# A change to a kernel

A Trainium2 kernel in raw Bass. Each change is traced through the code before it is run; then its result is given, and at the end why.

## The inputs

From the reference program:

~~~python
kernel_name = 'mk_xattn_ffn_d2_seqx_r8_1a2919'
~~~

The reference program's inputs, by name, type and shape:

~~~text
x: float32 [8, 128, 128]
ctx_1024: float32 [8, 120, 128]
mask_BxS2_bk0: bool [8, 120]
L0_xattn_Wv: float32 [8, 8]
L0_xattn_Wk: float32 [8, 8]
L0_xattn_Wq: float32 [8, 8]
L0_xattn_Wo: float32 [128, 128]
L0_xattn_bo: float32 [128]
L0_ffn_shared_up: float32 [2, 64, 128]
L0_ffn_shared_down: float32 [2, 128, 64]
L0_ffn_routed_up: float32 [16, 64, 128]
L0_ffn_routed_down: float32 [16, 128, 64]
L0_ffn_router_w: float32 [16, 128]
L1_xattn_Wq: float32 [128, 128]
L1_xattn_bq: float32 [128]
L1_xattn_Wk: float32 [128, 128]
L1_xattn_bk: float32 [128]
L1_xattn_Wv: float32 [128, 128]
L1_xattn_bv: float32 [128]
L1_xattn_Wo: float32 [128, 128]
L1_xattn_bo: float32 [128]
L1_ffn_q_node_w: float32 [15, 128]
L1_ffn_q_node_b: float32 [15]
L1_ffn_q_w1: float32 [16, 128, 64]
L1_ffn_q_b1: float32 [16, 64]
L1_ffn_q_w2: float32 [16, 64, 128]
L1_ffn_q_b2: float32 [16, 128]
L1_ffn_k_node_w: float32 [15, 128]
L1_ffn_k_node_b: float32 [15]
L1_ffn_k_w1: float32 [16, 128, 64]
L1_ffn_k_b1: float32 [16, 64]
L1_ffn_k_w2: float32 [16, 64, 128]
L1_ffn_k_b2: float32 [16, 128]
L1_ffn_v_node_w: float32 [15, 128]
L1_ffn_v_node_b: float32 [15]
L1_ffn_v_w1: float32 [16, 128, 64]
L1_ffn_v_b1: float32 [16, 64]
L1_ffn_v_w2: float32 [16, 64, 128]
L1_ffn_v_b2: float32 [16, 128]
~~~

## The kernel

This version passes the check below. Parts that the changes do not touch are left out, as marked.

~~~python
from contextlib import ExitStack
import concourse.bass as bass
from concourse import mybir
F32 = mybir.dt.float32
F32R = mybir.dt.float32r
F16 = mybir.dt.float16
BF16 = mybir.dt.bfloat16
U8 = mybir.dt.uint8
ALU = mybir.AluOpType
ACT = mybir.ActivationFunctionType
AX = mybir.AxisListType
B, T, D = 8, 128, 128
S2 = 120
HEADS, HD = 16, 8
BLOCKS, TILES = 4, 4
HALF = B // 2
NT = HALF * T
NK = HALF * S2
UNITS = B * TILES
VCOLS = 3 * HD + 1
EXPERTS, TOPK, PAIRS = 16, 4, 9
NETS, LEAVES, NODES, CHUNKS = 3, 16, 15, 8
UPB = NETS * CHUNKS
SEL = 64
EPS = 1e-5
SCALE = float(D) ** -0.5
NEG = -1e9
RING, LAG = 4, 2
CUTS, CUT = 6, 512
CUTS0, CUT0 = 3, 384
BIG = 2.0 ** 100
NORMS = ((0, 0), (0, 1), (1, 0), (1, 1), (2, 0), (3, 0), (2, 1), (3, 1))
C_ID, C_SX, C_BX, C_SK, C_BK, C_PART, C_LEAF, C_END = 0, 128, 129, 130, 131, 132, 135, 151
V_BK, V_BV, V_BQ, V_END = 0, 1, 2, 3
R_BO0, R_BO1, R_NB, R_END = 0, 128, 256, 256 + NETS * NODES
def build(nc: bass.Bass, x, ctx, ctxT, mask, consts, gsel, blockw, woT, up0, down0, router,
          attnw, cols, rows, w1, w2, nodew, leafb, out):
    stack = ExitStack()
    with stack:
        def sb(name, shape, dt=F32):
            return stack.enter_context(nc.sbuf_tensor(name, shape, dt))
        def sem(name):
            return stack.enter_context(nc.semaphore(name))
        bank = [stack.enter_context(nc.psum_tensor(f"bank{i}", [128, 512], F32)) for i in range(8)]
        TA, OUT = bank[0], bank[1]
        SC, SCT = (bank[2], bank[4]), (bank[3], bank[5])
        SIDE0, OTURN = bank[6], bank[7]
        UP, GATE, ACC = (bank[4], bank[5]), (bank[6], bank[3]), bank[7]
        FUP, FACC = bank[4:7], (bank[7], bank[3])
        TURN, SIDE, MIX = bank[0], bank[1], bank[2]
# ... lines 51 to 59 left out
        staged = sb("staged", [128, UPB * 128])
# ... lines 61 to 70 left out
        w2h, w2l = sb("w2h", [128, UPB * 128], F32R), sb("w2l", [128, UPB * 128], F32R)
# ... lines 72 to 87 left out
        acth, actl = ring[:, 0:RING, :], ring[:, RING:2 * RING, :]
# ... lines 89 to 107 left out
        rest = sb("rest", [T, HALF, EXPERTS])
        gate = sb("gate", [T, HALF, EXPERTS])
        gres = sb("gres", [T, HALF, EXPERTS])
        gparts = sb("gparts", [T, HALF, 3, EXPERTS], BF16)
        gT = sb("gT", [48, 2, NT], BF16)
        shared = sb("shared", [128, 8 * NT])
        gelu = shared[:, 0:2 * NT].rearrange("p (i t) -> p i t", i=2)
        gated = shared[:, 2 * NT:4 * NT].rearrange("p (i t) -> p i t", i=2)
        gsel_f32 = shared[0:48, 0:2 * NT].rearrange("p (c m) -> p c m", c=PAIRS - 1)
        maskf, kT1, vT1, cB = (shared[:, i * B * S2:(i + 1) * B * S2] for i in range(4))
        qkvT = shared[:, 0:NETS * NT].rearrange("p (n t) -> p n t", n=NETS)
        vnat = shared[:, NETS * NT:(NETS + 1) * NT].rearrange("p (b d) -> p b d", b=HALF)
        yT = sb("yT", [D, NT])
        mscale = sb("mscale", [128, B * S2])
# ... lines 122 to 145 left out
        s_w0, s_w1, s_w2 = sem("w0_loaded"), sem("w1_loaded"), sem("w2_loaded")
# ... lines 147 to 157 left out
        s_hi0, s_lo0, s_hi1, s_lo1, s_hi2, s_lo2 = (
            sem("w0_hi"), sem("w0_lo"), sem("w1_hi"), sem("w1_lo"), sem("w2_hi"), sem("w2_lo"))
# ... lines 160 to 163 left out
        s_up, s_gb, s_ge, s_ga, s_ah, s_al, s_dn = (
            sem("moe_up"), sem("gate_spread"), sem("gelu"), sem("gated"), sem("act_hi"), sem("act_lo"), sem("moe_down"))
# ... lines 166 to 177 left out
        def out_bank(b):
            return TA if b == B - 1 else OTURN
        block = stack.enter_context(nc.Block())
        @block.sync
        def _(sp):
# ... lines 183 to 186 left out
            sp.dma_start(ctx_sb[:, :, :], ctx.rearrange("b s d -> s b d")).then_inc(s_ctx, 16)
            sp.dma_start(staged[:, UP0], up0).then_inc(s_w0, 16)
            sp.dma_start(staged[:, DOWN0], down0).then_inc(s_w0, 16)
            sp.wait_ge(s_lo0, 2 * CUTS0)
            sp.dma_start(staged[:, :], w1).then_inc(s_w1, 16)
            sp.wait_ge(s_lo1, CUTS)
            sp.dma_start(staged[:, :], w2).then_inc(s_w2, 16)
            for b in range(B):
                sp.wait_ge(s_out, b + 1)
# ... lines 196 to 198 left out
        def _(pool):
            def reciprocal_deviation(k):
                pool.wait_ge(s_mv, k + 1)
                pool.tensor_scalar(vareps[:, k, :], meanvar[:, k, :, 1], EPS, None, ALU.add).then_inc(s_ve, 1)
                pool.wait_ge(s_ve, k + 1)
                pool.tensor_tensor(rstd[:, k, :], vareps[:, k, :], minushalf[:, :], ALU.pow).then_inc(s_rstd, 1)
            def prob_lo(n):
                pool.wait_ge(s_ph, n + 1)
                if n >= 3:
                    pool.wait_ge(s_pv, n - 2)
                pool.tensor_tensor(probl[:, n % 3, :], probT[:, n % 3, :], probh[:, n % 3, :], ALU.subtract).then_inc(s_pl, 1)
            def xlo(k):
                pool.wait_ge(s_xh, k + 1)
                pool.tensor_tensor(xl[:, k % 2, :], xnT[:, :], xh[:, k % 2, :].bitcast(F32), ALU.subtract).then_inc(s_xl, 1)
            def moe_lo(m):
                pool.wait_ge(s_ah, m + 1)
                if m >= RING:
                    pool.wait_ge(s_dn, m - RING + 1)
                src = gated if m % PAIRS else gelu
                pool.tensor_tensor(actl[:, m % RING, :], src[:, m % 2, :], acth[:, m % RING, :].bitcast(F32), ALU.subtract
                                   ).then_inc(s_al, 1)
            pool.memset(minushalf[:, :], -0.5).then_inc(s_memset, 1)
            pool.memset(vparts[:, :, :, 3 * HD:VCOLS], 1.0).then_inc(s_memset, 1)
            pool.memset(selrow[:, :, 3, :, :], 0.0).then_inc(s_selzero, 1)
            pool.wait_ge(s_memset, 1)
            reciprocal_deviation(0)
            pool.wait_ge(s_early, 16 * 4)
            pool.tensor_copy(idb[:, :], ident).then_inc(s_idb, 1)
            reciprocal_deviation(1)
            for n in range(UNITS):
                prob_lo(n)
                if n == 0:
                    pool.wait_ge(s_x, 16)
                    pool.wait_ge(s_mid, 16 * 6)
                    pool.tensor_tensor(xres[:, :, :], x0[:, :, :], rows_sb[:, None, R_BO0:R_BO0 + D].broadcast_to([T, B, D]),
                                       ALU.add).then_inc(s_xbo, 1)
                    pool.tensor_copy(gsel_sb[:, :, :], gsel_f32).then_inc(s_gsel, 1)
                if 4 <= n < 4 + 2 * CUTS0:
                    k = n - 4
                    lo, hi = (up0l, down0l)[k // CUTS0], (up0h, down0h)[k // CUTS0]
                    c = slice(k % CUTS0 * CUT0, (k % CUTS0 + 1) * CUT0)
                    pool.wait_ge(s_hi0, k + 1)
                    pool.tensor_tensor(lo[:, c], staged[:, k * CUT0:(k + 1) * CUT0], hi[:, c].bitcast(F32), ALU.subtract
                                       ).then_inc(s_lo0, 1)
                if 15 <= n < 15 + CUTS:
                    k = n - 15
                    pool.wait_ge(s_hi1, k + 1)
                    c = slice(k * CUT, (k + 1) * CUT)
                    pool.tensor_tensor(w1l[:, c], staged[:, c], w1h[:, c].bitcast(F32), ALU.subtract).then_inc(s_lo1, 1)
                if n == 22:
                    reciprocal_deviation(2)
                if n == 27:
                    xlo(0)
            for m in range(PAIRS):
                moe_lo(m)
                if m == 2:
                    reciprocal_deviation(3)
                if m == 4:
                    xlo(1)
            for m in range(PAIRS, 2 * PAIRS):
                moe_lo(m)
                if m == PAIRS + 1:
                    reciprocal_deviation(4)
            reciprocal_deviation(5)
            xlo(2)
            reciprocal_deviation(6)
            reciprocal_deviation(7)
            xlo(3)
        @block.scalar
        def _(act):
# ... lines 269 to 277 left out
            def sign_x(b):
                act.wait_ge(s_xraw, b + 1)
                if b:
                    act.wait_ge(s_xst, b)
                act.activation(usplit[:, 0, :], TA[:, :], ACT.Identity, scale=c_sb[:, C_SX:C_SX + 1]).then_inc(s_xsign, 1)
            def sign_k(b):
                act.wait_ge(s_kraw, b + 1)
                if b:
                    act.wait_ge(s_kst, b)
                act.activation(usplit[:, 1, 0:BLOCKS * S2], TA[:, 0:BLOCKS * S2], ACT.Identity, scale=c_sb[:, C_SK:C_SK + 1]
                               ).then_inc(s_ksign, 1)
            def value_part(k):
                act.wait_ge(s_ctx, 16)
                if k:
                    act.wait_ge(s_vp, 2)
                src = ctx_sb if k == 0 else shared[0:S2, 4 * NT:6 * NT].rearrange("s (b d) -> s b d", b=B)
                act.activation(vparts[:, :, :, k * HD:(k + 1) * HD].rearrange("s b h e -> s (b h) e"),
                               src[:, :, :].rearrange("s b (h e) -> s (b h) e", e=HD), ACT.Copy).then_inc(s_vp, 1)
            def exp_unit(n):
                act.wait_ge(s_sT, n + 1)
                if n >= 3:
                    act.wait_ge(s_pl, n - 2)
                act.activation(probT[:, n % 3, :], SCT[n % 2][0:S2, :], ACT.Exp, scale=SCALE).then_inc(s_p, 1)
            def prob_hi(n):
                act.wait_ge(s_p, n + 1)
                if n >= 3:
                    act.wait_ge(s_pv, n - 2)
                act.activation(probh[:, n % 3, :], probT[:, n % 3, :], ACT.Copy).then_inc(s_ph, 1)
            def turn_out(b):
                act.wait_ge(s_onp, b + 1)
                if b:
                    act.wait_ge(s_y0, b)
                act.activation(onT[:, :], out_bank(b)[:, 0:T], ACT.Copy).then_inc(s_onT, 1)
            def context_product(i):
                act.wait_ge(s_ck, i + 1)
                if i == 0:
                    act.wait_ge(s_gsel, 1)
                    act.wait_ge(s_vp, 4)
                dst, bias = [(kT1, V_BK), (vT1, V_BV), (aK, None), (cB, None)][i // 2]
                h = i % 2
                kw = {} if bias is None else {"bias": cols_sb[:, bias:bias + 1]}
                act.activation(dst[:, h * NK:(h + 1) * NK], SIDE0[:, 0:NK], ACT.Identity, **kw).then_inc(s_ckr, 1)
            def split_x(k):
                q = (0, 1, 3, 5)[k]
                act.wait_ge(s_xnT, q + 1)
                if k >= 2:
                    act.wait_ge(s_up, PAIRS * (k - 1))
                act.activation(xh[:, k % 2, :], xnT[:, :], ACT.Copy).then_inc(s_xh, 1)
            def exp_logits(h):
                act.wait_ge(s_lsh, h + 1)
                act.activation(lexp[:, :, :], lshift[:, :, :], ACT.Exp).then_inc(s_lex, 1)
            def w0_hi(k):
                if k == 0:
                    act.wait_ge(s_w0, 32)
                hi, c = (up0h, down0h)[k // CUTS0], slice(k % CUTS0 * CUT0, (k % CUTS0 + 1) * CUT0)
                act.activation(hi[:, c], staged[:, k * CUT0:(k + 1) * CUT0], ACT.Copy).then_inc(s_hi0, 1)
            def w1_hi(k):
                if k == 0:
                    act.wait_ge(s_w1, 16)
                c = slice(k * CUT, (k + 1) * CUT)
                act.activation(w1h[:, c], staged[:, c], ACT.Copy).then_inc(s_hi1, 1)
            sign_x(0)
            sign_k(0)
            value_part(0)
            value_part(1)
            for n in range(UNITS):
                b, p = divmod(n, TILES)
                if p == 0 and b >= 2:
# ... lines 346 to 350 left out
                if p == 1 and b + 1 < B:
                    sign_k(b + 1)
                if 2 <= n < 2 + 2 * CUTS0:
                    w0_hi(n - 2)
                if 14 <= n < 14 + CUTS:
                    w1_hi(n - 14)
                if 4 <= n < 12:
                    context_product(n - 4)
                if n == 26:
                    split_x(0)
                if n == 28:
                    exp_logits(0)
            turn_out(B - 2)
            def moe_hi(m):
                if m % PAIRS:
                    act.wait_ge(s_ga, m - m // PAIRS)
                else:
                    act.wait_ge(s_ge, m + 1)
                if m >= RING:
                    act.wait_ge(s_dn, m - RING + 1)
                src = gated if m % PAIRS else gelu
                act.activation(acth[:, m % RING, :], src[:, m % 2, :], ACT.Copy).then_inc(s_ah, 1)
            def moe_gelu(m):
                act.wait_ge(s_up, m + 1)
                if m == 0:
                    act.wait_ge(s_lb, 10)
                if m >= 2:
                    act.wait_ge(s_al, m - 1)
                act.activation(gelu[:, m % 2, :], UP[m % 2][:, :], ACT.Gelu).then_inc(s_ge, 1)
            def take_y(h):
                act.wait_ge(s_dn, PAIRS * (h + 1))
                if h:
                    act.wait_ge(s_yb, h)
                act.activation(yT[:, :], ACC[:, :], ACT.Copy).then_inc(s_yT, 1)
            def w2_hi(k):
                if k == 0:
                    act.wait_ge(s_w2, 16)
                c = slice(k * CUT, (k + 1) * CUT)
                act.activation(w2h[:, c], staged[:, c], ACT.Copy).then_inc(s_hi2, 1)
            def attn1_exp(h):
                act.wait_ge(s_am, 4 * h + 3)
                if h:
                    act.wait_ge(s_apT, h)
                for i in range(HALF):
                    act.activation(aexp[:, i, 0:S2], sc2[:, i * S2:(i + 1) * S2], ACT.Exp, bias=amax[:, i:i + 1],
                                   accum_out=asum[:, i:i + 1]).then_inc(s_ae, 1)
            def attn1_pT(h):
                act.wait_ge(s_apT, h + 1)
                if h:
                    act.wait_ge(s_av, h)
                act.activation(apT[0:S2, :, :].rearrange("p b t -> p (b t)"), TURN[0:S2, :], ACT.Copy).then_inc(s_aT, 1)
            def ffn_hi(m):
                act.wait_ge(s_fu, m + 1)
                if m >= RING:
                    act.wait_ge(s_fd, m - RING + 1)
                act.activation(acth[:, m % RING, :], FUP[m % 3][:, :], ACT.Relu).then_inc(s_fh, 1)
            def take_net(j):
                act.wait_ge(s_net, j + 1)
                if j == 3:
                    act.wait_ge(s_ds, 1)
                if j == 5:
                    act.wait_ge(s_vb, 1)
                act.activation(qkvT[:, j % 3, :], FACC[j % 2][:, :], ACT.Copy).then_inc(s_qkv, 1)
            def self_exp(h):
                act.wait_ge(s_dm, 2 * h + 2)
                for i in range(HALF):
                    act.activation(aexp[:, i, :], SIDE[:, i * T:(i + 1) * T], ACT.Exp, scale=SCALE, bias=amax[:, i:i + 1],
                                   accum_out=asum[:, i:i + 1]).then_inc(s_de, 1)
            def self_pT(h):
                act.wait_ge(s_dpT, h + 1)
                if h:
                    act.wait_ge(s_do, h)
                act.activation(apT[:, :, :].rearrange("p b t -> p (b t)"), TURN[:, :], ACT.Copy).then_inc(s_dT, 1)
            for c in range(PAIRS):
                moe_gelu(c)
                if c:
                    moe_hi(c - 1)
                if c == 1:
                    turn_out(B - 1)
                if c == 5:
                    split_x(1)
                if c == 7:
                    exp_logits(1)
            moe_hi(PAIRS - 1)
            for c in range(PAIRS):
                m = PAIRS + c
                moe_gelu(m)
                if c:
                    moe_hi(m - 1)
                if c == 1:
                    take_y(0)
                if c == 6:
                    attn1_exp(0)
            moe_hi(2 * PAIRS - 1)
            for k in range(CUTS):
                w2_hi(k)
            take_y(1)
            attn1_pT(0)
            split_x(2)
            for k in range(UPB):
                ffn_hi(k)
                if k >= CHUNKS and k % CHUNKS == 4:
                    take_net(k // CHUNKS - 1)
                if k == 9:
# ... lines 455 to 474 left out
        def _(dve):
            def ln_stats(k):
                l, h = NORMS[k]
                dve.wait_ge(*[(s_x, 16), (s_x1, HALF * (h + 1)), (s_x2, h + 1), (s_x3, HALF * (h + 1))][l])
                for i in range(HALF):
                    dve.bn_stats(stats[:, i, :], xs[l][:, HALF * h + i, :]).then_inc(s_stats, 1)
                dve.wait_ge(s_stats, HALF * (k + 1))
                for i in range(HALF):
                    last = dve.bn_aggr(meanvar[:, k, i, :], stats[:, i, :])
                last.then_inc(s_mv, 1)
            def normalize(k):
                l, h = NORMS[k]
                dve.wait_ge(s_rstd, k + 1)
                if k > 2:
                    dve.wait_ge(s_tp, k - 2)
                for i in range(HALF):
                    dve.tensor_scalar(xn[:, i, :], xs[l][:, HALF * h + i, :], meanvar[:, k, i, 0:1], rstd[:, k, i:i + 1],
                                      ALU.subtract, ALU.mult).then_inc(s_xn, 1)
            def take_xnT(q):
                dve.wait_ge(s_tp, q + 1)
                if q:
                    dve.wait_ge(*[(s_lg, 1), (s_lg, 2), (s_as, 1), (s_ns, 1), (s_as, 2)][q - 1])
                if q in (1, 2, 4):
                    dve.wait_ge(s_xl, {1: 1, 2: 2, 4: 3}[q])
                dve.tensor_copy(xnT[:, :], (SIDE0 if q == 0 else TURN)[:, :]).then_inc(s_xnT, 1)
# ... lines 500 to 507 left out
            def stack_x(b):
                dve.wait_ge(s_xsign, b + 1)
                if b >= 2:
                    dve.wait_ge(s_sT, 4 * b - 4)
                dve.scalar_tensor_tensor(xst[:, b % 2, :, :].rearrange("p j t -> p (j t)"), TA[:, :],
                                         c_sb[:, C_BX:C_BX + 1], usplit[:, 0, :].bitcast(F32), ALU.mult, ALU.add
                                         ).then_inc(s_xst, 1)
# ... lines 515 to 530 left out
            def max_unit(n):
                dve.wait_ge(s_sc, n + 1)
                if n >= 4:
                    dve.wait_ge(s_sT, n - 3)
                dve.tensor_reduce(negmax[:, n % 4, :], SC[n % 2][:, 0:BLOCKS * S2].rearrange("t (j k) -> t j k", k=S2),
                                  AX.X, ALU.max, negate=True).then_inc(s_nm, 1)
            def normalize_out(b):
                O = OUT[:, 0:HEADS * VCOLS].rearrange("t (h v) -> t h v", v=VCOLS)
                dve.wait_ge(s_pv, TILES * (b + 1))
                dve.reciprocal(rden[:, :], O[:, :, 3 * HD]).then_inc(s_rd, 1)
                dve.tensor_reduce(osum[:, :].rearrange("t (h e) -> t h e", e=HD),
                                  O[:, :, 0:3 * HD].rearrange("t h (s e) -> t h e s", s=3), AX.X, ALU.add).then_inc(s_rd, 1)
                dve.wait_ge(s_rd, 2 * b + 2)
                if b:
                    dve.wait_ge(s_onp, b)
                dve.tensor_tensor(onorm[:, :].rearrange("t (h e) -> t h e", e=HD), osum[:, :].rearrange("t (h e) -> t h e", e=HD),
                                  rden[:, :, None].broadcast_to([T, HEADS, HD]), ALU.mult).then_inc(s_on, 1)
            def add_x1(b):
                dve.wait_ge(s_y0, b + 1)
                dve.wait_ge(s_xbo, 1)
                dve.tensor_tensor(xres[:, b, :], out_bank(b)[:, D:2 * D], xres[:, b, :], ALU.add).then_inc(s_x1, 1)
            def mask_scale():
                dve.wait_ge(s_mid, 16 * 6)
                dve.wait_ge(s_gsel, 1)
                dve.tensor_scalar(mscale[:, :], mask_u8[:, :], SCALE, None, ALU.mult).then_inc(s_mk, 1)
            def mask_negative():
                dve.tensor_scalar(mneg, mask_u8[:, :], -NEG, NEG, ALU.mult, ALU.add).then_inc(s_mk, 1)
            def mask_bias_scale():
                dve.wait_ge(s_ckr, 8)
                dve.wait_ge(s_mk, 2)
                dve.tensor_tensor(cmask[:, :], cB, mscale[:, :], ALU.mult).then_inc(s_mk, 1)
            def mask_bias_add():
                dve.wait_ge(s_mk, 3)
                dve.tensor_tensor(cmask[:, :], cmask[:, :], mneg, ALU.add).then_inc(s_mk, 1)
            def take_vo(h):
                dve.wait_ge(s_ck, 9 + h)
                dve.tensor_tensor(vo[:, HALF * h:HALF * (h + 1), :], SIDE0[0:S2, :].rearrange("s (b d) -> s b d", d=D),
                                  rows_sb[0:S2, None, R_BO1:R_BO1 + D].broadcast_to([S2, HALF, D]), ALU.add).then_inc(s_vo, 1)
            def gate_start(h):
                L = (SIDE0 if h == 0 else MIX)[:, 0:HALF * EXPERTS].rearrange("t (b e) -> t b e", e=EXPERTS)
                dve.wait_ge(s_lg, h + 1)
                dve.tensor_reduce(lmax[:, :], L, AX.X, ALU.max).then_inc(s_gstep, 1)
                dve.wait_ge(s_gstep, 17 * h + 1)
                if h:
                    dve.wait_ge(s_lex, h)
                dve.tensor_tensor(lshift[:, :, :], L, lmax[:, :, None].broadcast_to([T, HALF, EXPERTS]), ALU.subtract
                                  ).then_inc(s_lsh, 1)
            def gate_step(h, step):
                g0 = 17 * h
                if step == 0:
                    softmax_sum(h, g0)
                if step == 1:
                    four_largest(g0)
                if step == 2:
                    gate_off_top(g0)
                if step == 3:
                    gate_in_parts(h, g0)
# ... lines 588 to 595 left out
            def four_largest(g0):
                dve.wait_ge(s_gstep, g0 + 4)
                for i in range(HALF):
                    dve.max(top8[:, i, :], probs[:, i, :]).then_inc(s_gstep, 1)
                dve.wait_ge(s_gstep, g0 + 8)
                dve.memset(top8[:, :, TOPK:8], -1.0).then_inc(s_gstep, 1)
            def gate_off_top(g0):
                dve.wait_ge(s_gstep, g0 + 9)
                for i in range(HALF):
                    dve.match_replace(rest[:, i, :], top8[:, i, :], probs[:, i, :], 0.0).then_inc(s_gstep, 1)
                dve.wait_ge(s_gstep, g0 + 13)
                dve.tensor_tensor(gate[:, :, :], probs[:, :, :], rest[:, :, :], ALU.subtract).then_inc(s_gstep, 1)
            def gate_in_parts(h, g0):
                dve.wait_ge(s_gstep, g0 + 14)
# ... lines 610 to 612 left out
                dve.wait_ge(s_gstep, g0 + 15)
                dve.tensor_tensor(gres[:, :, :], gate[:, :, :], gparts[:, :, 0, :], ALU.subtract).then_inc(s_gstep, 1)
                dve.wait_ge(s_gstep, g0 + 16)
                dve.tensor_copy(gparts[:, :, 1, :], gres[:, :, :]).then_inc(s_gstep, 1)
                dve.wait_ge(s_gstep, g0 + 17)
                dve.tensor_tensor(gparts[:, :, 2, :], gres[:, :, :], gparts[:, :, 1, :], ALU.subtract).then_inc(s_gp, 1)
            def take_gateT(h):
                dve.wait_ge(s_gTp, h + 1)
                dve.tensor_copy(gT[:, h, :], (SIDE0 if h == 0 else MIX)[0:48, :].bitcast(BF16)[:, 0:NT]).then_inc(s_gT, 1)
            def moe_gated(m):
                r = m - m // PAIRS - 1
                dve.wait_ge(s_ge, m + 1)
                dve.wait_ge(s_gb, r + 1)
                if m >= 2:
                    dve.wait_ge(s_al, m - 1)
                dve.tensor_tensor(gated[:, m % 2, :], gelu[:, m % 2, :], GATE[r % 2][:, :], ALU.mult).then_inc(s_ga, 1)
            def add_x2(h):
                dve.wait_ge(s_yb, h + 1)
                half = xres[:, HALF * h:HALF * (h + 1), :].rearrange("t b d -> t (b d)")
                dve.tensor_tensor(half, TURN[:, :], half, ALU.add).then_inc(s_x2, 1)
            def attn1_mask(h):
                dve.wait_ge(s_as, h + 1)
                dve.wait_ge(s_mk, 4)
                dve.tensor_tensor(sc1, SIDE[:, 0:NK], mscale[:, h * NK:(h + 1) * NK], ALU.mult).then_inc(s_am, 1)
                dve.wait_ge(s_am, 4 * h + 1)
                if h:
                    dve.wait_ge(s_ae, HALF * h)
                dve.tensor_tensor(sc2[:, :], sc1, cmask[:, h * NK:(h + 1) * NK], ALU.add).then_inc(s_am, 1)
                dve.wait_ge(s_am, 4 * h + 2)
                dve.tensor_reduce(amax[:, :], sc2[:, :].rearrange("t (b k) -> t b k", k=S2), AX.X, ALU.max, negate=True
                                  ).then_inc(s_am, 1)
            def add_x3(h):
                dve.wait_ge(s_ae, HALF * (h + 1))
                dve.reciprocal(arec[:, :], asum[:, :]).then_inc(s_am, 1)
                dve.wait_ge(s_am, 4 * h + 4)
                dve.wait_ge(s_av, h + 1)
                for i in range(HALF):
                    b = HALF * h + i
                    dve.scalar_tensor_tensor(xres[:, b, :], MIX[:, i * T:(i + 1) * T], arec[:, i:i + 1], xres[:, b, :],
                                             ALU.mult, ALU.add).then_inc(s_x3, 1)
            def leaf_part(k):
                if k == 0:
# ... lines 655 to 657 left out
                src = sres[:, :, :] if k else leafb_sb[:, :, :]
                dve.tensor_copy(spart[:, k, :, :], src).then_inc(s_lb, 1)
                dve.wait_ge(s_lb, 2 * k + 1)
                dve.tensor_tensor(spart[:, 2, :, :] if k else sres[:, :, :], src, spart[:, k, :, :], ALU.subtract).then_inc(s_lb, 1)
            def leaf_merge(k):
                part = spart[:, k, :, :].rearrange("p a n -> p (a n)")
# ... lines 664 to 666 left out
                if k == 0:
                    dve.tensor_scalar(merged, part, take, None, ALU.mult).then_inc(s_lb, 1)
                else:
                    dve.scalar_tensor_tensor(merged, part, take, merged, ALU.mult, ALU.add).then_inc(s_lb, 1)
            def leaf_down():
                dve.wait_ge(s_lb, 7)
                dve.tensor_copy(ldown[:, :, :], scomb[:, :, 64:192]).then_inc(s_lb, 1)
            def leaf_up(a):
                dve.tensor_tensor(lup[:, a, :, :], scomb[:, a, None, 0:64].broadcast_to([128, LEAVES, 64]),
                                  c_sb[:, C_LEAF:C_LEAF + LEAVES, None].broadcast_to([128, LEAVES, 64]), ALU.mult
                                  ).then_inc(s_lb, 1)
            def w2_lo(k):
                dve.wait_ge(s_hi2, k + 1)
                c = slice(k * CUT, (k + 1) * CUT)
                dve.tensor_tensor(w2l[:, c], staged[:, c], w2h[:, c].bitcast(F32), ALU.subtract).then_inc(s_lo2, 1)
            def route(h):
                t0 = 11 * h
                dve.wait_ge(s_ns, h + 1)
                dve.tensor_tensor(nscore[:, :, :], SIDE[:, 0:HALF * NETS * NODES].rearrange("t (b n) -> t b n", b=HALF),
                                  rows_sb[:, None, R_NB:R_NB + NETS * NODES].broadcast_to([T, HALF, NETS * NODES]), ALU.add
                                  ).then_inc(s_tree, 1)
                dve.wait_ge(s_tree, t0 + 1)
                dve.tensor_scalar(right[:, :, :].rearrange("t g n -> t (g n)"), nscore[:, :, :].rearrange("t b n -> t (b n)"),
                                  0.0, None, ALU.is_ge).then_inc(s_tree, 1)
                dve.wait_ge(s_tree, t0 + 2)
                dve.tensor_copy(lev[1][:, :, 1], right[:, :, 0]).then_inc(s_tree, 1)
                dve.tensor_scalar(lev[1][:, :, 0], right[:, :, 0], -1.0, 1.0, ALU.mult, ALU.add).then_inc(s_tree, 1)
                for d in range(1, 4):
                    n = 2 ** d
                    dve.wait_ge(s_tree, t0 + 2 + 2 * d)
                    kids = lev[d + 1][:, :, :].rearrange("t g (n two) -> t g n two", two=2)
                    dve.tensor_tensor(kids[:, :, :, 1], lev[d][:, :, :], right[:, :, n - 1:2 * n - 1], ALU.mult).then_inc(s_tree, 1)
                    dve.wait_ge(s_tree, t0 + 3 + 2 * d)
                    dve.tensor_tensor(kids[:, :, :, 0], lev[d][:, :, :], kids[:, :, :, 1], ALU.subtract).then_inc(s_tree, 1)
                dve.wait_ge(s_tree, t0 + 10)
                leaf = lev[4][:, :, :].rearrange("t (b n) l -> t b n l", b=HALF)
                if h:
                    dve.wait_ge(s_selp, h)
                dve.tensor_scalar(selrow[:, :, 0:3, 0, :], leaf, -1.0, 1.0, ALU.mult, ALU.add).then_inc(s_tree, 1)
                for s in (1, 2, 3):
                    last = dve.tensor_copy(selrow[:, :, 0:3, s, :], leaf)
                last.then_inc(s_selrow, 1)
            def take_selT(h):
                dve.wait_ge(s_selp, h + 1)
                dve.tensor_copy(selT[:, h, :, :], SIDE[:, :].bitcast(BF16).rearrange("p (a t) -> p a t", a=2)).then_inc(s_selT, 1)
            def ffn_lo(m):
                dve.wait_ge(s_fh, m + 1)
                if m >= RING:
                    dve.wait_ge(s_fd, m - RING + 1)
                dve.scalar_tensor_tensor(actl[:, m % RING, :], FUP[m % 3][:, :], 0.0, acth[:, m % RING, :].bitcast(F32),
                                         ALU.max, ALU.subtract).then_inc(s_fl, 1)
            def self_v(h):
                dve.wait_ge(s_vb, h + 1)
                if h:
                    dve.wait_ge(s_do, h)
                dve.tensor_copy(vnat[:, :, :].rearrange("t b d -> t (b d)"), TURN[:, :]).then_inc(s_vn, 1)
            def self_max(h):
                dve.wait_ge(s_ds, h + 1)
                dve.tensor_reduce(dmax[:, :], SIDE[:, :].rearrange("t (b k) -> t b k", k=T), AX.X, ALU.max).then_inc(s_dm, 1)
                dve.wait_ge(s_dm, 2 * h + 1)
                dve.tensor_scalar(amax[:, :], dmax[:, :], -SCALE, None, ALU.mult).then_inc(s_dm, 1)
            def self_rec(h):
                dve.wait_ge(s_de, HALF * (h + 1))
                dve.reciprocal(arec[:, :], asum[:, :]).then_inc(s_dr, 1)
# ... lines 731 to 790 left out
                    gate_start(0)
                if n >= 29:
                    gate_step(0, n - 29)
            add_x1(B - 2)
            gate_step(0, 3)
            take_gateT(0)
            for c in range(PAIRS):
                if c:
                    moe_gated(c)
                if c == 0:
                    normalize_out(B - 1)
                if c == 2:
                    add_x1(B - 1)
                    ln_stats(3)
                if c == 3:
                    normalize(3)
                if c == 4:
                    take_xnT(1)
                if c == 6:
                    gate_start(1)
                if c == 8:
                    for step in range(4):
                        gate_step(1, step)
            take_gateT(1)
            for c in range(PAIRS):
                if c:
                    moe_gated(PAIRS + c)
                if c == 2:
                    add_x2(0)
                    ln_stats(4)
                if c == 4:
                    normalize(4)
                    take_xnT(2)
                if c == 5:
                    attn1_mask(0)
            for k in range(CUTS):
                w2_lo(k)
            add_x3(0)
            ln_stats(5)
            normalize(5)
            take_xnT(3)
            route(0)
            take_selT(0)
# ... lines 834 to 872 left out
        def _(pe):
            def split_product(dst, w, x_, w_cols, first, last):
                (wh, wl), (x_hi, x_lo) = w, x_
                pe.matmul(dst, wl[:, w_cols], x_hi, start=first, stop=False)
                pe.matmul(dst, wh[:, w_cols], x_lo, start=False, stop=False)
                return pe.matmul(dst, wh[:, w_cols], x_hi, start=False, stop=last)
# ... lines 879 to 893 left out
            def keys(p, j, b):
                return kst[32 * p:32 * p + 32, b % 2, j, :]
            def queries(p, j, b):
                return xst[32 * p:32 * p + 32, b % 2, j, :]
# ... lines 898 to 919 left out
            def values(n):
                b, p = divmod(n, TILES)
                pe.wait_ge(s_ph, n + 1)
                pe.wait_ge(s_pl, n + 1)
                if n == 0:
                    pe.wait_ge(s_vp, 4)
                    pe.wait_ge(s_memset, 2)
                    pe.wait_ge(s_cvo, 1)
                if p == 0 and b:
                    pe.wait_ge(s_rd, 2 * b)
                for j in range(BLOCKS):
                    h = BLOCKS * j + p
                    dst = OUT[:, h * VCOLS:(h + 1) * VCOLS]
                    pe.matmul(dst, probl[:, n % 3, j * T:(j + 1) * T], vparts[:, b, h, :], start=True, stop=False)
                    last = pe.matmul(dst, probh[:, n % 3, j * T:(j + 1) * T], vparts[:, b, h, :], start=False, stop=True)
                last.then_inc(s_pv, 1)
            def turn_out(b):
                pe.wait_ge(s_on, b + 1)
                if b == B - 1:
                    pe.wait_ge(s_kst, B)
                elif b:
                    pe.wait_ge(s_x1, b)
                pe.transpose(out_bank(b)[:, 0:T], onorm[:, :], ident).then_inc(s_onp, 1)
            def project_out(b):
                pe.wait_ge(s_onT, b + 1)
                pe.matmul(out_bank(b)[:, D:2 * D], onT[:, :], cvo[:, :], start=True, stop=True).then_inc(s_y0, 1)
            def context_product(i):
                h = i % 2
                if i:
                    pe.wait_ge(s_ckr, i)
                lhsT, rhs = [(attnw_sb[:, 1, :], ctxT_sb), (attnw_sb[:, 2, :], ctxT_sb), (attnw_sb[:, 0, :], kT1),
                             (cols_sb[:, V_BQ:V_BQ + 1].broadcast_to([128, 128]), kT1)][i // 2]
                pe.matmul(SIDE0[:, 0:NK], lhsT, rhs[:, h * NK:(h + 1) * NK], start=True, stop=True).then_inc(s_ck, 1)
# ... lines 953 to 961 left out
            def turn_xn(q):
                pe.wait_ge(s_xn, HALF * (q + 1))
                pe.wait_ge(*[(s_vo, 2), (s_x1, B), (s_xnT, 2), (s_aT, 1), (s_xnT, 4), (s_aT, 2)][q])
                for i in range(HALF):
                    last = pe.transpose((SIDE0 if q == 0 else TURN)[:, i * T:(i + 1) * T], xn[:, i, :], ident)
                last.then_inc(s_tp, 1)
            def logits(h):
                pe.wait_ge(s_xnT, h + 1)
                for i in range(HALF):
                    last = pe.matmul((SIDE0 if h == 0 else MIX)[:, i * EXPERTS:(i + 1) * EXPERTS], xnT[:, i * T:(i + 1) * T],
                                     router_sb[:, :], start=True, stop=True)
                last.then_inc(s_lg, 1)
            def gateT(h):
                pe.wait_ge(s_gp, h + 1)
                for i in range(HALF):
                    last = pe.transpose((SIDE0 if h == 0 else MIX)[0:48, :].bitcast(BF16)[:, i * T:(i + 1) * T],
                                        gparts[:, i, :, :].rearrange("t s e -> t (s e)"), idb[:, :])
                last.then_inc(s_gTp, 1)
            def moe_up(m):
                h, c = divmod(m, PAIRS)
                if c == 0:
                    pe.wait_ge(s_xl, h + 1)
                if m >= 2:
                    pe.wait_ge(s_ge, m - 1)
                split_product(UP[m % 2][:, :], (up0h, up0l), (xh[:, h, :], xl[:, h, :]), slice(c * 128, (c + 1) * 128), True, True
                              ).then_inc(s_up, 1)
            def moe_gate(m):
                r = m - m // PAIRS - 1
                if m % PAIRS == 1:
                    pe.wait_ge(s_gT, m // PAIRS + 1)
                if r >= 2:
                    pe.wait_ge(s_ga, r - 1)
                pe.matmul(GATE[r % 2][:, :], gsel_sb[:, m % PAIRS - 1, :], gT[:, m // PAIRS, :], start=True, stop=True
                          ).then_inc(s_gb, 1)
            def moe_down(m):
                h, c = divmod(m, PAIRS)
                pe.wait_ge(s_al, m + 1)
                if c == 0:
                    pe.wait_ge(*((s_yT, h) if h else (s_x1, B - 1)))
                split_product(ACC[:, :], (down0h, down0l), (acth[:, m % RING, :], actl[:, m % RING, :]),
                              slice(c * 128, (c + 1) * 128), c == 0, c == PAIRS - 1).then_inc(s_dn, 1)
            def turn_y(h):
                pe.wait_ge(s_yT, h + 1)
                pe.wait_ge(s_xnT, 2 * h + 2)
                for i in range(HALF):
                    last = pe.transpose(TURN[:, i * T:(i + 1) * T], yT[:, i * T:(i + 1) * T], ident)
                last.then_inc(s_yb, 1)
            def attn1_scores(h):
                pe.wait_ge(s_xnT, 3 + 2 * h)
                if h:
                    pe.wait_ge(s_selT, 1)
                for i in range(HALF):
                    b = HALF * h + i
                    last = pe.matmul(SIDE[:, i * S2:(i + 1) * S2], xnT[:, i * T:(i + 1) * T], aK[:, b * S2:(b + 1) * S2],
                                     start=True, stop=True)
                last.then_inc(s_as, 1)
            def attn1_pT(h):
                pe.wait_ge(s_ae, HALF * (h + 1))
                for i in range(HALF):
                    last = pe.transpose(TURN[0:S2, i * T:(i + 1) * T], aexp[:, i, 0:S2], ident)
                last.then_inc(s_apT, 1)
            def attn1_values(h):
                pe.wait_ge(s_aT, h + 1)
                pe.wait_ge(*((s_x3, HALF * h) if h else (s_gT, 2)))
                for i in range(HALF):
                    b = HALF * h + i
                    last = pe.matmul(MIX[:, i * T:(i + 1) * T], apT[0:S2, i, :], vo[:, b, :], start=True, stop=True)
                last.then_inc(s_av, 1)
            def node_scores(h):
                pe.wait_ge(s_xnT, 4 + 2 * h)
                pe.wait_ge(s_late, 32)
                pe.wait_ge(s_am, 4 * h + 1)
                for i in range(HALF):
                    last = pe.matmul(SIDE[:, i * NETS * NODES:(i + 1) * NETS * NODES], xnT[:, i * T:(i + 1) * T],
                                     nodew_sb[:, :], start=True, stop=True)
                last.then_inc(s_ns, 1)
# ... lines 1038 to 1045 left out
            def net_rows(net):
                return slice(SEL * (net % 2), SEL * (net % 2) + SEL), net // 2
# ... lines 1048 to 1081 left out
            def self_turn_v(h):
                pe.wait_ge(s_qkv, NETS * (h + 1))
                pe.wait_ge(*((s_dT, 2) if h else (s_xnT, 6)))
                for i in range(HALF):
                    last = pe.transpose(TURN[:, i * T:(i + 1) * T], qkvT[:, 2, i * T:(i + 1) * T], ident)
                last.then_inc(s_vb, 1)
# ... lines 1088 to 1094 left out
            def self_pT(h):
                pe.wait_ge(s_de, HALF * (h + 1))
                pe.wait_ge(s_vn, 1)
                for i in range(HALF):
                    last = pe.transpose(TURN[:, i * T:(i + 1) * T], aexp[:, i, :], ident)
                last.then_inc(s_dpT, 1)
            def self_values(h):
                pe.wait_ge(s_dT, h + 1)
                pe.wait_ge(s_vn, h + 1)
                pe.wait_ge(*((s_out, HALF) if h else (s_x3, B)))
                for i in range(HALF):
                    last = pe.matmul(MIX[:, i * T:(i + 1) * T], apT[:, i, :], vnat[:, i, :], start=True, stop=True)
                last.then_inc(s_do, 1)
# ... lines 1108 to 1137 left out
                if n == 26:
                    logits(0)
            project_out(B - 2)
            pe.wait_ge(s_lo0, 2 * CUTS0)
            pe.wait_ge(s_nm, UNITS)
            pe.wait_ge(s_p, UNITS)
            for c in range(PAIRS + LAG):
                if c < PAIRS:
                    moe_up(c)
                    if c == 1:
                        gateT(0)
                    if c:
                        moe_gate(c)
                if c < 2:
                    values(UNITS - 2 + c)
                if c == 2:
                    turn_out(B - 1)
                if c == 3:
                    project_out(B - 1)
                if c == 5:
                    turn_xn(1)
                if c == 6:
                    logits(1)
                if c == 10:
                    gateT(1)
                if c >= LAG:
                    moe_down(c - LAG)
            for c in range(PAIRS + LAG):
                m = PAIRS + c
                if c < PAIRS:
                    moe_up(m)
                    if c == 1:
                        turn_y(0)
                    if c:
                        moe_gate(m)
                if c >= LAG:
                    moe_down(m - LAG)
                if c == 4:
                    turn_xn(2)
                if c == 5:
                    attn1_scores(0)
                if c == 8:
                    attn1_pT(0)
                if c == 10:
                    attn1_values(0)
            turn_xn(3)
            node_scores(0)
            turn_sel(0)
            for k in range(UPB + LAG):
                if k == 2:
# ... lines 1188 to 1279 left out
def kernel(**inputs):
# ... lines 1281 to 1286 left out
    for name, a in _layout(inputs).items():
        arrays[f"in_{name}_dram"] = a
        args.append(nc.dram_tensor(f"in_{name}_dram", a.shape, _mybir.dt.from_np(a.dtype), kind="ExternalInput").ap())
    args.append(nc.dram_tensor("out_0_dram", (B, T, D), _mybir.dt.from_np(_np.dtype("float32")), kind="ExternalOutput").ap())
# ... lines 1291 to 1294 left out
~~~

## The check

Each version is built for the chip and then run in the instruction-level simulator with its race detector on. The run must end, and the outputs must be finite and agree with the reference within bounds. A version can fail by a data race, a semaphore race, a deadlock, NaN or inf, wrong values, a read of memory that it has not written, or a refusal by the build. The simulator fills memory that was never written with NaN and refuses most reads of bytes that still belong to an earlier tile.

## Change 1, to the kernel above

~~~diff
--- before.py
+++ after.py
@@ -25,7 +25,8 @@
 EPS = 1e-5
 SCALE = float(D) ** -0.5
 NEG = -1e9
-RING, LAG = 4, 2
+RING = 4
+LAG0, LAG = 3, 2
 CUTS, CUT = 6, 512
 CUTS0, CUT0 = 3, 384
 BIG = 2.0 ** 100
@@ -111,8 +112,8 @@
         gparts = sb("gparts", [T, HALF, 3, EXPERTS], BF16)
         gT = sb("gT", [48, 2, NT], BF16)
         shared = sb("shared", [128, 8 * NT])
-        gelu = shared[:, 0:2 * NT].rearrange("p (i t) -> p i t", i=2)
-        gated = shared[:, 2 * NT:4 * NT].rearrange("p (i t) -> p i t", i=2)
+        gated = shared[:, 0:RING * NT].rearrange("p (i t) -> p i t", i=RING)
+        gelu = shared[:, 6 * NT:8 * NT].rearrange("p (i t) -> p i t", i=2)
         gsel_f32 = shared[0:48, 0:2 * NT].rearrange("p (c m) -> p c m", c=PAIRS - 1)
         maskf, kT1, vT1, cB = (shared[:, i * B * S2:(i + 1) * B * S2] for i in range(4))
         qkvT = shared[:, 0:NETS * NT].rearrange("p (n t) -> p n t", n=NETS)
@@ -214,9 +215,13 @@
                 pool.wait_ge(s_ah, m + 1)
                 if m >= RING:
                     pool.wait_ge(s_dn, m - RING + 1)
-                src = gated if m % PAIRS else gelu
-                pool.tensor_tensor(actl[:, m % RING, :], src[:, m % 2, :], acth[:, m % RING, :].bitcast(F32), ALU.subtract
+                src = gated[:, m % RING, :] if m % PAIRS else gelu[:, m % 2, :]
+                pool.tensor_tensor(actl[:, m % RING, :], src, acth[:, m % RING, :].bitcast(F32), ALU.subtract
                                    ).then_inc(s_al, 1)
+            def w2_lo(k):
+                pool.wait_ge(s_hi2, k + 1)
+                c = slice(k * CUT, (k + 1) * CUT)
+                pool.tensor_tensor(w2l[:, c], staged[:, c], w2h[:, c].bitcast(F32), ALU.subtract).then_inc(s_lo2, 1)
             pool.memset(minushalf[:, :], -0.5).then_inc(s_memset, 1)
             pool.memset(vparts[:, :, :, 3 * HD:VCOLS], 1.0).then_inc(s_memset, 1)
             pool.memset(selrow[:, :, 3, :, :], 0.0).then_inc(s_selzero, 1)
@@ -245,19 +250,20 @@
                     pool.wait_ge(s_hi1, k + 1)
                     c = slice(k * CUT, (k + 1) * CUT)
                     pool.tensor_tensor(w1l[:, c], staged[:, c], w1h[:, c].bitcast(F32), ALU.subtract).then_inc(s_lo1, 1)
+                if 27 <= n < 27 + CUTS:
+                    w2_lo(n - 27)
                 if n == 22:
                     reciprocal_deviation(2)
                 if n == 27:
                     xlo(0)
-            for m in range(PAIRS):
+            w2_lo(CUTS - 1)
+            for m in range(2 * PAIRS):
                 moe_lo(m)
                 if m == 2:
                     reciprocal_deviation(3)
                 if m == 4:
                     xlo(1)
-            for m in range(PAIRS, 2 * PAIRS):
-                moe_lo(m)
-                if m == PAIRS + 1:
+                if m == PAIRS + 4:
                     reciprocal_deviation(4)
             reciprocal_deviation(5)
             xlo(2)
@@ -336,6 +342,11 @@
                     act.wait_ge(s_w1, 16)
                 c = slice(k * CUT, (k + 1) * CUT)
                 act.activation(w1h[:, c], staged[:, c], ACT.Copy).then_inc(s_hi1, 1)
+            def w2_hi(k):
+                if k == 0:
+                    act.wait_ge(s_w2, 16)
+                c = slice(k * CUT, (k + 1) * CUT)
+                act.activation(w2h[:, c], staged[:, c], ACT.Copy).then_inc(s_hi2, 1)
             sign_x(0)
             sign_k(0)
             value_part(0)
@@ -354,6 +365,8 @@
                     w0_hi(n - 2)
                 if 14 <= n < 14 + CUTS:
                     w1_hi(n - 14)
+                if 26 <= n < 26 + CUTS:
+                    w2_hi(n - 26)
                 if 4 <= n < 12:
                     context_product(n - 4)
                 if n == 26:
@@ -368,13 +381,15 @@
                     act.wait_ge(s_ge, m + 1)
                 if m >= RING:
                     act.wait_ge(s_dn, m - RING + 1)
-                src = gated if m % PAIRS else gelu
-                act.activation(acth[:, m % RING, :], src[:, m % 2, :], ACT.Copy).then_inc(s_ah, 1)
+                src = gated[:, m % RING, :] if m % PAIRS else gelu[:, m % 2, :]
+                act.activation(acth[:, m % RING, :], src, ACT.Copy).then_inc(s_ah, 1)
             def moe_gelu(m):
                 act.wait_ge(s_up, m + 1)
                 if m == 0:
                     act.wait_ge(s_lb, 10)
-                if m >= 2:
+                if m >= 2 and (m - 2) % PAIRS:
+                    act.wait_ge(s_ga, m - 2 - (m - 2) // PAIRS)
+                elif m >= 2:
                     act.wait_ge(s_al, m - 1)
                 act.activation(gelu[:, m % 2, :], UP[m % 2][:, :], ACT.Gelu).then_inc(s_ge, 1)
             def take_y(h):
@@ -382,11 +397,6 @@
                 if h:
                     act.wait_ge(s_yb, h)
                 act.activation(yT[:, :], ACC[:, :], ACT.Copy).then_inc(s_yT, 1)
-            def w2_hi(k):
-                if k == 0:
-                    act.wait_ge(s_w2, 16)
-                c = slice(k * CUT, (k + 1) * CUT)
-                act.activation(w2h[:, c], staged[:, c], ACT.Copy).then_inc(s_hi2, 1)
             def attn1_exp(h):
                 act.wait_ge(s_am, 4 * h + 3)
                 if h:
@@ -421,31 +431,22 @@
                 if h:
                     act.wait_ge(s_do, h)
                 act.activation(apT[:, :, :].rearrange("p b t -> p (b t)"), TURN[:, :], ACT.Copy).then_inc(s_dT, 1)
-            for c in range(PAIRS):
-                moe_gelu(c)
-                if c:
-                    moe_hi(c - 1)
-                if c == 1:
+            for m in range(2 * PAIRS):
+                moe_gelu(m)
+                if m:
+                    moe_hi(m - 1)
+                if m == 1:
                     turn_out(B - 1)
-                if c == 5:
+                if m == 5:
                     split_x(1)
-                if c == 7:
+                if m == 7:
                     exp_logits(1)
-            moe_hi(PAIRS - 1)
-            for c in range(PAIRS):
-                m = PAIRS + c
-                moe_gelu(m)
-                if c:
-                    moe_hi(m - 1)
-                if c == 1:
+                if m == PAIRS + 3:
                     take_y(0)
-                if c == 6:
-                    attn1_exp(0)
             moe_hi(2 * PAIRS - 1)
-            for k in range(CUTS):
-                w2_hi(k)
+            attn1_exp(0)
+            attn1_pT(0)
             take_y(1)
-            attn1_pT(0)
             split_x(2)
             for k in range(UPB):
                 ffn_hi(k)
@@ -623,9 +624,9 @@
                 r = m - m // PAIRS - 1
                 dve.wait_ge(s_ge, m + 1)
                 dve.wait_ge(s_gb, r + 1)
-                if m >= 2:
-                    dve.wait_ge(s_al, m - 1)
-                dve.tensor_tensor(gated[:, m % 2, :], gelu[:, m % 2, :], GATE[r % 2][:, :], ALU.mult).then_inc(s_ga, 1)
+                if m >= RING:
+                    dve.wait_ge(s_al, m - RING + 1)
+                dve.tensor_tensor(gated[:, m % RING, :], gelu[:, m % 2, :], GATE[r % 2][:, :], ALU.mult).then_inc(s_ga, 1)
             def add_x2(h):
                 dve.wait_ge(s_yb, h + 1)
                 half = xres[:, HALF * h:HALF * (h + 1), :].rearrange("t b d -> t (b d)")
@@ -675,10 +676,6 @@
                 dve.tensor_tensor(lup[:, a, :, :], scomb[:, a, None, 0:64].broadcast_to([128, LEAVES, 64]),
                                   c_sb[:, C_LEAF:C_LEAF + LEAVES, None].broadcast_to([128, LEAVES, 64]), ALU.mult
                                   ).then_inc(s_lb, 1)
-            def w2_lo(k):
-                dve.wait_ge(s_hi2, k + 1)
-                c = slice(k * CUT, (k + 1) * CUT)
-                dve.tensor_tensor(w2l[:, c], staged[:, c], w2h[:, c].bitcast(F32), ALU.subtract).then_inc(s_lo2, 1)
             def route(h):
                 t0 = 11 * h
                 dve.wait_ge(s_ns, h + 1)
@@ -794,37 +791,33 @@
             add_x1(B - 2)
             gate_step(0, 3)
             take_gateT(0)
-            for c in range(PAIRS):
-                if c:
-                    moe_gated(c)
-                if c == 0:
+            for m in range(2 * PAIRS):
+                if m % PAIRS:
+                    moe_gated(m)
+                if m == 0:
                     normalize_out(B - 1)
-                if c == 2:
+                if m == 2:
                     add_x1(B - 1)
                     ln_stats(3)
-                if c == 3:
+                if m == 3:
                     normalize(3)
-                if c == 4:
+                if m == 4:
                     take_xnT(1)
-                if c == 6:
+                if m == 6:
                     gate_start(1)
-                if c == 8:
+                if m == PAIRS - 1:
                     for step in range(4):
                         gate_step(1, step)
-            take_gateT(1)
-            for c in range(PAIRS):
-                if c:
-                    moe_gated(PAIRS + c)
-                if c == 2:
+                if m == PAIRS:
+                    take_gateT(1)
+                if m == PAIRS + 4:
                     add_x2(0)
                     ln_stats(4)
-                if c == 4:
+                if m == PAIRS + 6:
                     normalize(4)
+                if m == PAIRS + 7:
                     take_xnT(2)
-                if c == 5:
-                    attn1_mask(0)
-            for k in range(CUTS):
-                w2_lo(k)
+            attn1_mask(0)
             add_x3(0)
             ln_stats(5)
             normalize(5)
@@ -1141,44 +1134,36 @@
             pe.wait_ge(s_lo0, 2 * CUTS0)
             pe.wait_ge(s_nm, UNITS)
             pe.wait_ge(s_p, UNITS)
-            for c in range(PAIRS + LAG):
-                if c < PAIRS:
-                    moe_up(c)
-                    if c == 1:
+            for m in range(2 * PAIRS + LAG0):
+                if m < 2 * PAIRS:
+                    moe_up(m)
+                    if m == 1:
                         gateT(0)
-                    if c:
-                        moe_gate(c)
-                if c < 2:
-                    values(UNITS - 2 + c)
-                if c == 2:
+                    if m == PAIRS + 1:
+                        gateT(1)
+                    if m % PAIRS:
+                        moe_gate(m)
+                if m < 2:
+                    values(UNITS - 2 + m)
+                if m == 2:
                     turn_out(B - 1)
-                if c == 3:
+                if m == 3:
                     project_out(B - 1)
-                if c == 5:
+                if m == 5:
                     turn_xn(1)
-                if c == 6:
+                if m == 6:
                     logits(1)
-                if c == 10:
-                    gateT(1)
-                if c >= LAG:
-                    moe_down(c - LAG)
-            for c in range(PAIRS + LAG):
-                m = PAIRS + c
-                if c < PAIRS:
-                    moe_up(m)
-                    if c == 1:
-                        turn_y(0)
-                    if c:
-                        moe_gate(m)
-                if c >= LAG:
-                    moe_down(m - LAG)
-                if c == 4:
+                if m >= LAG0:
+                    moe_down(m - LAG0)
+                if m == PAIRS + 4:
+                    turn_y(0)
+                if m == PAIRS + 6:
                     turn_xn(2)
-                if c == 5:
+                if m == PAIRS + 7:
                     attn1_scores(0)
-                if c == 8:
+                if m == PAIRS + 10:
                     attn1_pT(0)
-                if c == 10:
+                if m == PAIRS + 11:
                     attn1_values(0)
             turn_xn(3)
             node_scores(0)
~~~

### Trace

1. The hunks in order.
- Constants: `RING = 4`, `LAG0, LAG = 3, 2`.
- `gated` becomes four slots in `shared` columns 0..2047. `gelu` keeps two slots, now in 3072..4095.
- Pool: `moe_lo` reads `gated[:, m % RING]`. `w2_lo` moves here from DVE, at n = 27..31 and once after the loop. The two MoE loops merge, and `reciprocal_deviation(4)` moves to m = 13.
- ACT: `w2_hi` moves to n = 26..31. `moe_hi` gets the new source. `moe_gelu` waits on `s_ga`, or on `s_al` for m = 2, 11. The loops merge, `take_y(0)` goes to m = 12, and the tail is `attn1_exp(0)`, `attn1_pT(0)`, `take_y(1)`.
- DVE: `moe_gated` waits `s_al >= m-3`. The loop merges; `take_gateT(1)` goes to 9, `add_x2(0)`/`ln_stats(4)` to 13, `normalize(4)` to 15, `take_xnT(2)` to 16, and `attn1_mask(0)` after the loop.
- PE: merged loop over 21 trips, `moe_down(m-3)`, `gateT(1)` at 10, `turn_y(0)` at 13, `turn_xn(2)` at 15, `attn1_scores(0)` at 16, `attn1_pT(0)` at 19, `attn1_values(0)` at 20.

2. W2 split. `staged` holds 24*128 = 3072 columns, which is 6 cuts of 512. ACT at n = 26..31 runs k = 0..5. Pool at n = 27..31 runs k = 0..4, then `w2_lo(CUTS - 1)` runs k = 5, so `s_lo2` still reaches 6. The load of w2 waits `s_lo1 >= 6`, and each `w1l` cut waits for its `s_hi1`, so w1 is fully consumed. Pool finishes w1 at n = 20, before ACT blocks on `s_w2` at n = 26. Pool then waits only for ACT cuts issued one unit earlier. The operands are SBUF only, and the F32R output has the same form as `w1l`, so they are legal for GpSimd. The definitions of `w2h, w2l` show their own allocations; views in lines left out cannot be checked.

3. New `gelu` columns 3072..4095. `cB` is columns 2880..3839. Could `moe_gelu(0)` overwrite it early? `mask_bias_scale` reads `cB` on DVE, and `moe_gelu(0)` waits `s_lb >= 10`, the last leaf increment (2+2+3+1+2 = 10). The call order of the mask and leaf steps lies in lines left out, so this is not fully closed. The second value source is 2048..3071, outside `gelu`. `gated` occupies the union of the old two buffers; its first write follows `s_ge >= 2`, hence `s_lb`. `qkvT` and `vnat` come later, once the MoE is drained.

4. Slot reuse of `gelu`. For m = 3, `s_ga >= 1` means `moe_gated(1)`, the only reader of that slot. For m = 12, 10 - 1 = 9, and `moe_gated(10)` is the ninth increment. For m = 2 and m = 11 the slot held chunk 0 or 9, read by ACT and Pool; `s_al >= 1` or `>= 10` covers both, because `moe_lo` waits `s_ah`. For m = 10, `s_ga >= 8` is chunk 8. All closed.

5. Slot reuse of `gated`. m = 4 writes slot 0 behind `s_al >= 1`; m = 5 needs `s_al >= 2`, the reader of chunk 1; m = 13 needs 10; m = 17 needs 14. Pool's `moe_lo(m-4)` is done, and ACT's `moe_hi(m-4)` before it. Closed.

6. First trips for deadlock. PE at 3: `moe_gate(3)` needs `s_ga >= 1`; `project_out(7)` needs ACT's `turn_out` at 1; then `moe_down(0)` needs `s_al >= 1`. DVE at 2 waits for that projection only after `moe_gated(2)`. DVE at 4 waits for `turn_xn(1)` at PE 5, whose `moe_gate(5)` needs `s_ga >= 3`, already given. ACT at 5 does `moe_hi(4)` with `s_dn >= 1`, then `split_x(1)`. In general `moe_hi(m)` needs `moe_down(m-4)`, issued at PE trip m-1, and that needs `moe_lo(m-4)`. No cycle.

7. The half boundary. DVE at 8 finishes `gate_step(1, ..)` after ACT's `exp_logits(1)` at 7. PE at 9 needs `s_xl >= 2`, from Pool after chunk 4. PE at 10 runs `gateT(1)` with `s_gp >= 2`; DVE at 9 takes it; `moe_gate(10)` then has `s_gT >= 2` and r = 8, `s_ga >= 7`. PE at 12 issues `moe_up(12)` and `moe_gate(12)` before `moe_down(9)`, which waits `s_yT >= 1`. ACT at 12 gives it after `s_dn >= 9` (`moe_down(8)`, PE 11), with `moe_gelu(12)` satisfied by `s_up >= 13` and `moe_hi(11)` by `s_dn >= 8`. `ACC` is therefore read before its next group starts.

8. Late trips. PE at 13 runs `turn_y(0)` into bank 0, long read by `take_xnT(1)`. DVE at 13 follows `moe_gated(13)` with `add_x2(0)` and `ln_stats(4)`; Pool at 13 takes `s_mv >= 5` after `moe_lo(13)`, which needs `moe_gated(13)`, issued earlier on DVE. PE at 15 needs `s_xn >= 12`. DVE at 15 has `s_gb >= 14` because `moe_gate(15)` precedes the transpose. PE at 16 needs `s_xnT >= 3`; DVE's `moe_gated(16)` needs `s_al >= 13` and `s_gb >= 15`, both available. The last down product, 17, is at PE 20.

9. `attn1_exp(0)` comes after `moe_hi(17)` (`s_ga >= 16`, `s_dn >= 14`) and waits `s_am >= 3`, given after the DVE loop, with scores from PE 16. PE at 19 gets `s_ae >= 4` and transposes; ACT's `attn1_pT(0)` then feeds PE 20. `moe_down(17)` precedes `attn1_values(0)`, so `take_y(1)` gets `s_dn >= 18`. No cycle.

10. ACT swapped `take_y(1)` and `attn1_pT(0)`, so `turn_xn(3)` waiting `s_aT >= 1` no longer implies that bank 7 was read. Can the first FFN down product, into `FACC[0]` = bank 7, overtake that read? Its activation comes from `ffn_hi(0)`, issued on ACT after `take_y(1)` and `split_x(2)`. The Trainium skill's PSUM page states that the ScalarE queue is strict FIFO. The exact wait in `ffn_down` is left out, but the operand passes through `s_fh`. On banks 3 and 6, DVE's `moe_gated` reads precede `normalize(5)`, whose `s_xn` gates `turn_xn(3)`. `w2_lo` leaving DVE removes no needed order there.

11. `moe_gate` still alternates banks 6 and 3 behind `s_ga >= r-1`, and `UP` behind `s_ge >= m-1`, so matmul writes and readers stay apart. `attn1_mask(0)` on DVE follows every `moe_gated`.

12. Weighing: no fault found. The riskiest new access is `gelu` over the columns of `cB`; `act.wait_ge(s_lb, 10)` is the line expected to close it, subject to the unseen DVE order. Next is bank 7 after the swap, closed through `ffn_hi`. The forecast is a pass.

Verdict before the run: it passes the check (chance of passing: 86 in 100).

### Result

The version passed the check.

## Why change 1 passed

A near version deadlocked:

~~~text
DeadlockException: Deadlock detected!
simulate(): machine quiescent with 25 timeline(s) still parked — deadlock:
  core 0 I-1420: parked on SemWait { wait: SyncWait { sync_type: semaphore, id: 179, ant_name: Some("attn1_out"), wait_mode: sem_ge_imm, wait_value: Some(1), wait_reg: None }, receive_overhead_ns: 7 }
  core 0 I-296: parked on SemWait { wait: SyncWait { sync_type: semaphore, id: 120, ant_name: Some("meanvar"), wait_mode: sem_ge_imm, wait_value: Some(6), wait_reg: None }, receive_overhead_ns: 35 }
[cut]
~~~

From that version to this one (the hunks that bear on the fault; 3 others are left out):

~~~diff
--- before.py
+++ after.py
@@ -434,27 +432,20 @@
                     act.wait_ge(s_do, h)
                 act.activation(apT[:, :, :].rearrange("p b t -> p (b t)"), TURN[:, :], ACT.Copy).then_inc(s_dT, 1)
-            for c in range(PAIRS):
-                moe_gelu(c)
-                if c:
-                    moe_hi(c - 1)
-                if c == 1:
+            for m in range(2 * PAIRS):
+                moe_gelu(m)
+                if m:
+                    moe_hi(m - 1)
+                if m == 1:
                     turn_out(B - 1)
-                if c == 5:
+                if m == 5:
                     split_x(1)
-                if c == 7:
+                if m == 7:
                     exp_logits(1)
-            moe_hi(PAIRS - 1)
-            for c in range(PAIRS):
-                m = PAIRS + c
-                moe_gelu(m)
-                if c:
-                    moe_hi(m - 1)
-                if c == 1:
+                if m == PAIRS + 3:
                     take_y(0)
-                if c == 6:
-                    attn1_exp(0)
             moe_hi(2 * PAIRS - 1)
+            attn1_exp(0)
+            attn1_pT(0)
             take_y(1)
-            attn1_pT(0)
             split_x(2)
             for k in range(UPB):
@@ -1146,42 +1135,34 @@
             pe.wait_ge(s_nm, UNITS)
             pe.wait_ge(s_p, UNITS)
-            for c in range(PAIRS + LAG0):
-                if c < PAIRS:
-                    moe_up(c)
-                    if c == 1:
+            for m in range(2 * PAIRS + LAG0):
+                if m < 2 * PAIRS:
+                    moe_up(m)
+                    if m == 1:
                         gateT(0)
-                    if c:
-                        moe_gate(c)
-                if c < 2:
-                    values(UNITS - 2 + c)
-                if c == 2:
+                    if m == PAIRS + 1:
+                        gateT(1)
+                    if m % PAIRS:
+                        moe_gate(m)
+                if m < 2:
+                    values(UNITS - 2 + m)
+                if m == 2:
                     turn_out(B - 1)
-                if c == 3:
+                if m == 3:
                     project_out(B - 1)
-                if c == 5:
+                if m == 5:
                     turn_xn(1)
-                if c == 6:
+                if m == 6:
                     logits(1)
-                if c == 10:
-                    gateT(1)
-                if c >= LAG0:
-                    moe_down(c - LAG0)
-            for c in range(PAIRS + LAG0):
-                m = PAIRS + c
-                if c < PAIRS:
-                    moe_up(m)
-                    if c == 1:
-                        turn_y(0)
-                    if c:
-                        moe_gate(m)
-                if c >= LAG0:
+                if m >= LAG0:
                     moe_down(m - LAG0)
-                if c == 4:
+                if m == PAIRS + 4:
+                    turn_y(0)
+                if m == PAIRS + 6:
                     turn_xn(2)
-                if c == 5:
+                if m == PAIRS + 7:
                     attn1_scores(0)
-                if c == 8:
+                if m == PAIRS + 10:
                     attn1_pT(0)
-                if c == 10:
+                if m == PAIRS + 11:
                     attn1_values(0)
             turn_xn(3)
~~~

The fragile place is the end of the MoE loops, where PE and ACT each put one attention step beside the last down product. `take_y(1)` waits for `s_dn` 18, which only `moe_down(17)` supplies. `attn1_values(0)` waits for `s_aT` 1, from ACT's `attn1_pT(0)`.

In the near version `LAG0` is 3, so PE reached `attn1_values(0)` at c = 10, after `moe_down(16)`. `moe_down(17)` came only at c = 11. ACT ran `take_y(1)` before `attn1_pT(0)`. Each queue held the step that the other needed. The message shows the consequences: the wait for `attn1_out` 1 is likely DVE's in `add_x3(0)`, and the wait for `meanvar` 6 is Pool's in `reciprocal_deviation(5)`. The excerpt names neither the PE nor the ACT wait; that pair follows from the code.

The passing version breaks the cycle twice: `moe_down(m - LAG0)` runs chunk 17 at m = 20 before `if m == PAIRS + 11:`, and ACT issues `attn1_pT(0)` ahead of `take_y(1)`. By the code either alone would open this cycle; neither alone was run. The kernel before the change kept ACT's old order but had lag 2, so `moe_down(17)` preceded `attn1_values(0)` at c = 10. The rule comes from the code: a wait must not stand ahead, on its queue, of work its own increment depends on.

The trace in hindsight. The forecast was right. Step 9 decided it: "`moe_down(17)` precedes `attn1_values(0)`, so `take_y(1)` gets `s_dn >= 18`". Recounted, 17 + 3 = 20 and 9 + 11 = 20, with the down product first in that trip. Step 10 treated ACT's swap only as a bank 7 hazard; the swap also removes the wait cycle. Step 3 rested on left-out call order and leaf code, step 10 on the unseen `ffn_down`, and step 2 on unseen views of `w2h, w2l`. The pass settles these doubts for the simulator's check only, not for the chip.

To carry over. When the lag of a software pipeline grows, recount in which trip the last delayed product is issued relative to the side steps placed in the drain trips. Then check the order in which the consuming engine waits for that product and for those side steps.
